# A change to a kernel

A Trainium2 kernel in raw Bass. Each change is traced through the code before it is run; then its result is given, and at the end why.

## The inputs

From the reference program:

~~~python
kernel_name = 'mk_adaln_d4_jaxref_r8_7465a9'
~~~

The reference program's inputs, by name, type and shape:

~~~text
L0_attn_hidden_states: float32 [1, 2048, 128]
L0_attn_w_dec_attn: float32 [128, 128]
L0_attn_w_out: float32 [128, 256]
L0_attn_b_out: float32 [128]
L0_ffn_w_r1: float32 [128, 32]
L0_ffn_b_r1: float32 [32]
L0_ffn_w_r2: float32 [32, 8]
L0_ffn_b_r2: float32 [8]
L0_ffn_w_h1: float32 [128, 32]
L0_ffn_b_h1: float32 [32]
L0_ffn_w_h2: float32 [32, 1]
L0_ffn_b_h2: float32 [1]
L0_ffn_expert_w1: float32 [8, 256, 64]
L0_ffn_expert_b1: float32 [8, 64]
L0_ffn_expert_w2: float32 [8, 64, 384]
L0_ffn_expert_b2: float32 [8, 384]
L0_ffn_w_s1: float32 [256, 64]
L0_ffn_b_s1: float32 [64]
L0_ffn_w_s2: float32 [64, 384]
L0_ffn_b_s2: float32 [384]
L0_ffn_shared_weight: float32 []
L0_ffn_w_f1: float32 [128, 256]
L0_ffn_b_f1: float32 [256]
L0_ffn_w_f2: float32 [256, 128]
L0_ffn_b_f2: float32 [128]
L0_ffn_integration_weight: float32 [128]
L0_ffn_mu: float32 [128]
L0_c: float32 [1, 128]
L0_wmod: float32 [128, 768]
L1_attn_w_qkv: float32 [384, 128]
L1_attn_w_out: float32 [128, 128]
L1_attn_b_out: float32 [128]
L1_attn_proj: float32 [8, 16, 128]
L1_ffn_w_in: float32 [512, 128]
L1_ffn_w_out: float32 [128, 256]
L1_ffn_w1: float32 [512, 128]
L1_ffn_w2: float32 [8, 128, 256]
L1_ffn_wg: float32 [2, 128]
L1_ffn_we: float32 [8, 128]
L1_ffn_gb: float32 [2]
L1_ffn_eb: float32 [8]
L1_c: float32 [1, 128]
L1_wmod: float32 [128, 768]
L2_attn_WQ: float32 [16, 8, 128]
L2_attn_WK: float32 [16, 8, 128]
L2_attn_WV: float32 [16, 8, 128]
L2_attn_WO: float32 [128, 128]
L2_attn_gamma: float32 [128]
L2_attn_beta: float32 [128]
L2_ffn_router_weight: float32 [128, 16]
L2_ffn_gate_up_proj: float32 [16, 128, 128]
L2_ffn_gate_up_proj_bias: float32 [16, 128]
L2_ffn_down_proj: float32 [16, 64, 128]
L2_ffn_down_proj_bias: float32 [16, 128]
L2_c: float32 [1, 128]
L2_wmod: float32 [128, 768]
L3_attn_Wz: float32 [128, 128]
L3_attn_bz: float32 [128]
L3_attn_Wx: float32 [128, 128]
L3_attn_bx: float32 [128]
L3_attn_WB: float32 [128, 16]
L3_attn_bB: float32 [16]
L3_attn_WC: float32 [128, 16]
L3_attn_bC: float32 [16]
L3_attn_Wdt: float32 [128, 128]
L3_attn_bdt: float32 [128]
L3_attn_A_log: float32 [128, 16]
L3_attn_Wout: float32 [128, 128]
L3_attn_bout: float32 [128]
L3_ffn_gate_w: float32 [128, 8]
L3_ffn_w1: float32 [8, 128, 512]
L3_ffn_w3: float32 [8, 128, 512]
L3_ffn_w2: float32 [8, 512, 128]
L3_c: float32 [1, 128]
L3_wmod: float32 [128, 768]
~~~

## The kernel

This version passes the check below. Parts that the changes do not touch are left out, as marked.

~~~python
import numpy as np
import concourse.bass as bass
from concourse import mybir
F32 = mybir.dt.float32
BF16 = mybir.dt.bfloat16
U32 = mybir.dt.uint32
ALU = mybir.AluOpType
ACT = mybir.ActivationFunctionType
AX = mybir.AxisListType
S, D, NT, NC, W = 2048, 128, 16, 4, 512
NJ = (2 * W + 8 * 127) // 128
SPEC = [
    ("c0", [("ident", 128), ("mask", 128), ("mask0", 128), ("block", 128), ("iota", 16), ("ind", 16), ("ccol", 4), ("pio", 1), ("three", 32)]),
# ... lines 14 to 19 left out
    ("l2", [("wq", 128), ("wqs", 128), ("wk", 128), ("wks", 128), ("wvr", 1024), ("wo2", 128), ("gam", 1), ("bet", 1),
            ("rw", 16), ("gup", 2048), ("gb", 8), ("ub", 8), ("dwn", 1024), ("dbn", 128)]),
    ("l3", [("wz", 128), ("bz", 1), ("wx", 128), ("bx", 1), ("wbc", 32), ("bbc", 32), ("wdt", 128), ("bdt", 1),
            ("alog", 16), ("wo3", 128), ("bo3", 128), ("gw", 8)]),
]
# ... lines 25 to 30 stand in the diff
class Tok:
    def __init__(self, key, n, t):
        self.key, self.n, self.t, self.first = key, n, t, self
class Buf:
    def __init__(self, ap, w=()):
        self.ap, self.w, self.last = ap, list(w), False
# ... lines 37 to 39 left out
class Queues:
    ENG = ["PE", "ACT", "DVE", "POOL", "SP"]
    LAT = {"PE": 205, "ACT": 190, "DVE": 150, "POOL": 160, "SP": 0}
    def __init__(self):
# ... lines 44 to 48 left out
        self.warm = 0.0
# ... lines 50 to 63 left out
    def emit(self, alt, deps):
# ... lines 65 to 70 left out
        eng, fn, cost, tset, dma = alt
        t = self.start(alt, deps)
        if eng == "ACT" and tset and self.tset not in tset:
            self.tset = tset[0]
# ... lines 75 to 81 stand in the diff
        for d in deps:
            if self.known[eng].get(d.key, 0) < d.n:
# ... lines 84 to 87 left out
        self.items[eng].append((sorted(need.items()), fn, key, by))
        self.free[eng] = t + (cost if not dma else 1050 if eng == "POOL" else 50)
        return Tok(key, self.count[key], t + cost + (0 if dma else self.LAT[eng]))
class Slots:
    def __init__(self, bufs):
        self.bufs, self.promised, self.n, self.line = list(bufs), 0, len(bufs), []
    def take(self, k):
        self.bufs.sort(key=lambda b: (b.last, max([x.t for x in b.w], default=0)))
        out, self.bufs = self.bufs[:k], self.bufs[k:]
        return out
    def give(self, b, toks):
        b.w = list(toks)
        self.bufs.append(b)
class Strand:
    def __init__(self, pri, gen):
        self.pri, self.gen, self.value, self.done = pri, gen, None, False
# ... lines 104 to 165 left out
def build(nc, x_d, cs_d, w3_d, pk, temps, out_d):
    from contextlib import ExitStack
    ctx = ExitStack()
    with ctx:
        def sb(name, shape, dt=F32):
            return ctx.enter_context(nc.sbuf_tensor(name, shape, dt))
        Q = Queues()
        G = {g: sb("g_" + g, [128, n]) for g, n in GROUP_COLS.items()}
        V = {}
        for g, items in SPEC:
            at = 0
            for name, n in items:
                V[name] = G[g][:, at:at + n]
                at += n
        xs = sb("xs", [128, NT, D])
        early = sb("early", [128, 4 * S])
# ... lines 182 to 190 stand in the diff
        gate7 = sb("gate7", [128, 128])
        mc = sb("mc", [128, 24])
        pc = sb("pc", [128, 64])
        Acol = sb("Acol", [128, 16])
        brow2 = sb("brow2", [128, 128])
        identb = sb("identb", [128, 128], BF16)
        oneb = sb("oneb", [128, 128], BF16)
        zerob = sb("zerob", [1, 128], BF16)
        carry2 = sb("carry2", [128, NC, 8])
        carry3 = sb("carry3", [128, NC, 16])
# ... lines 201 to 207 stand in the diff
        edge = sb("edge", [128, 16])
        smb = [sb(f"smb{c}", [128, 64], BF16) for c in range(NC)]
        slot = [sb(f"slot{c}", [128, 24], U32) for c in range(NC)]
        sx = [nc.dram_tensor(f"sx{c}", (NJ * 128, D), F32, kind="Internal").ap() for c in range(NC)]
        so = [nc.dram_tensor(f"so{c}", (NJ * 128, D), F32, kind="Internal").ap() for c in range(NC)]
        psum = [ctx.enter_context(nc.psum_tensor(f"ps{i}", [128, W], F32)) for i in range(8)]
# ... lines 214 to 220 stand in the diff
            return Op([("PE", fn, cost, None, None)], deps)
        def MM(chains, deps, passes=4, zero=True):
            cost = 0
            for out, prods in chains:
                cost += sum(max(passes * width(r) / 2.4, 27 * passes) + 3 for _, r in prods)
            def fn(e):
                for out, prods in chains:
                    for i, (l, r) in enumerate(prods):
                        last = e.matmul(out, l, r, start=(i == 0), stop=(i == len(prods) - 1))
                return last
            return PEop(fn, cost, deps)
        def MMadd(prods, deps, stop=False, start=False):
            cost = sum(4 * width(r) / 2.4 + 3 for _, _, r in prods)
            def fn(e):
# ... lines 235 to 237 left out
            return PEop(fn, cost, deps)
        def MMsum(prods, deps, left):
            at = []
# ... lines 241 to 243 left out
            def fn(e):
# ... lines 245 to 248 left out
        def TR(pairs, deps):
            def fn(e):
                for o, i in pairs:
                    last = e.transpose(o, i, V["ident"])
                return last
            return PEop(fn, len(pairs) * 107, deps)
        def AC(out, in_, func, deps, bias=0.0, scale=1.0, accum=None):
            f = getattr_act(func)
            def fn(e):
# ... lines 258 to 260 left out
            cost = 70 + width(out) / 1.2 + 93 * (sum(not isinstance(x, float) for x in (bias, scale)) + (accum is not None))
            return Op([("ACT", fn, cost, SETS.get(func), None)], deps)
        def vec(fn, out, deps, eng, n=None, rate=1.0, more=0):
# ... lines 264 to 273 left out
        def TT(out, a, b, op, deps, eng=("DVE",)):
            return vec(lambda e: e.tensor_tensor(out, a, b, op), out, deps, eng)
# ... lines 276 to 278 left out
        def CP(out, a, deps, eng=("DVE",)):
            return vec(lambda e: e.tensor_copy(out, a), out, deps, eng, rate=fast(out, a))
        def EV(out, a, deps):
            return Op([("ACT", lambda e: e.activation(out, a, ACT.Copy), 60 + width(out) / 1.2, None, None),
                       ("DVE", lambda e: e.tensor_copy(out, a), 68 + width(out) / 0.96, None, None)], deps)
# ... lines 284 to 291 left out
        def many(fns, n, deps, eng=("DVE",), more=0):
            def fn(e):
# ... lines 294 to 300 left out
        def three(parts, src, n, deps):
            a = yield vec(lambda e: e.tensor_copy(parts[0:96, :], src[0:96, :]), parts, deps, ("DVE",))
            for k in (64, 32):
                a = yield vec(lambda e, k=k: e.tensor_tensor(src[0:k, :], src[0:k, :], parts[0:k, :], ALU.subtract), parts, [a], ("DVE",))
                a = yield vec(lambda e, k=k: e.tensor_copy(parts[0:k, :], src[0:k, :]), parts, [a], ("DVE",))
            return a
# ... lines 307 to 312 left out
        BOTH = ("DVE", "POOL")
        take = lambda pool, k=1: ("take", pool, k)
        load = {}
        done = {}
        xt = [None] * NC
        hTt, Vt = [None] * NC, [None] * NC
        L0A_last, L0F_last, lent, begun = [], [], [], []
        c2t, c3t = {}, {}
        def tile4(b):
            return b.rearrange("p (t n) -> p t n", t=4)
        def tl(ap, i):
            return ap[:, i * 128:(i + 1) * 128]
        tbase = {}
        at = 0
# ... lines 327 to 349 left out
        def prep():
# ... lines 351 to 393 left out
            GT = yield take(TL, 3)
            for k, seg in enumerate((2, 5)):
# ... lines 396 to 401 left out
                t3 = yield STT(tile4(m.ap), ge, -1.0, tile4(bs[k].ap), ALU.add, ALU.mult, [t2] + m.w)
                t3 = yield TS(m.ap, m.ap, 0.25, None, ALU.max, None, [t3])
                t4 = yield STT(ge, ge, -1.0, tile4(m.ap), ALU.add, ALU.mult, [t3])
# ... lines 405 to 409 left out
            GB = lambda l: tl(GT[1].ap, l)
            ga, gb = done["G0"], done["G1"]
            done["gate0"] = yield CP(gate0[:, :], GA(0), [ga])
# ... lines 413 to 420 left out
            t5 = yield TS(pc[:, 25:26], V["iw"], 0.5, None, ALU.mult, None, [lf])
            done["f0c"] = [t1, t2, t3, t4, t5]
# ... lines 423 to 429 stand in the diff
                for half in range(2):
                    (b,) = yield take(PS)
# ... lines 432 to 434 left out
                    t2 = yield CP(CQ[:, o:o + 4, :], tile4(b.ap), [t])
                    PS.give(b, [t2])
                    ts.append(t2)
                    tw.append(t)
# ... lines 439 to 442 left out
            a = yield TT(V["wo1"], V["wo1"], GA(1), ALU.mult, [l1, ga], BOTH)
            b = yield TT(V["bo1"], V["bo1"], GA(1), ALU.mult, [l1, ga], BOTH)
            done["L1A"] = [a, b]
            used += [a, b]
            gw1, gw2 = tl(GT[2].ap, 0), tl(GT[2].ap, 1)
            h1 = yield TS(gw1, GB(1), 0.5, None, ALU.mult, None, [gb] + GT[2].w, BOTH)
            w = V["wou"].rearrange("p (k n) -> p k n", k=2)
            a = yield TT(w, w, gw1.unsqueeze(1).broadcast_to([128, 2, 128]), ALU.mult, [l1, h1], BOTH)
            w = V["w21"].rearrange("p (k n) -> p k n", k=16)
            b = yield TT(w, w, gw1.unsqueeze(1).broadcast_to([128, 16, 128]), ALU.mult, [l1, h1], ("POOL",))
            done["L1F"] = [a, b]
            used += [a, b]
            l2 = load["l2"]
            (p,) = yield take(PS)
            t = yield MM([(p.ap[:, 0:128], [(V["bet"].broadcast_to([128, 128]), V["wo2"])])], [l2] + p.w)
            t2 = yield TT(brow2[:, :], p.ap[:, 0:128], GA(2), ALU.mult, [t, ga])
            PS.give(p, [t2])
            t3 = yield STT(V["wo2"], V["wo2"], V["gam"], GA(2), ALU.mult, ALU.mult, [l2, t, ga])
            done["L2A"] = [t2, t3]
# ... lines 462 to 468 stand in the diff
            l3 = load["l3"]
            t1 = yield AC(Acol[:, :], V["alog"], "Exp", [l3])
            t2 = yield TS(Acol[:, :], Acol[:, :], -1.0, None, ALU.mult, None, [t1])
            t3 = yield TS(V["wo3"], V["wo3"], 0.5, None, ALU.mult, None, [l3], BOTH)
            t3 = yield TT(V["wo3"], V["wo3"], GA(3), ALU.mult, [t3, ga], BOTH)
            t4 = yield TT(V["bo3"], V["bo3"], GA(3), ALU.mult, [l3, ga], BOTH)
            t5 = yield TS(V["bz"], V["bz"], 0.5, None, ALU.mult, None, [l3], BOTH)
            done["L3A"] = [t2, t3, t4, t5]
            t6 = yield TS(gate7[:, :], GB(3), 0.5, None, ALU.mult, None, [gb], BOTH)
            done["L3F"] = [t6, l3]
# ... lines 479 to 525 left out
        def weights(c, E, oh, w, ts):
            s = sm[c]
            se = s[:, 300:300 + 4 * E].rearrange("p (t n) -> p t n", t=4)
            s2 = s[:, 364:364 + 4 * E].rearrange("p (t n) -> p t n", t=4)
            a = yield TT(se, oh[:, :, 0, :], w[:, 0, :].unsqueeze(2).broadcast_to([128, 4, E]), ALU.mult, ts)
            b = yield TT(s2, oh[:, :, 1, :], w[:, 1, :].unsqueeze(2).broadcast_to([128, 4, E]), ALU.mult, ts)
            a = yield TT(se, se, s2, ALU.add, [a, b])
            return se, a
        def project_out(c, a, t, w, ws):
# ... lines 535 to 537 left out
            t3 = yield TT(xc, tile4(p.ap), xc, ALU.add, [t2] + xt[c])
# ... lines 539 to 541 left out
        def turned(src, t):
            (p,) = yield take(PS)
            t2 = yield TR([(tl(p.ap, i), tl(src.ap, i)) for i in range(4)], t + p.w)
            TL.give(src, [t2])
            (o,) = yield take(TL)
            t3 = yield EV(o.ap, p.ap, [t2] + o.w)
            PS.give(p, [t3])
            return o, t3
        def bias_rows(c, row, t):
            xc = xs[:, 4 * c:4 * c + 4, :]
# ... lines 552 to 558 stand in the diff
            h = h.ap
            wd = load["a0"]
            p = yield take(PS, 3)
            t1 = yield MM([(p[0].ap, [(V["wdec"], h)])], [th, wd] + p[0].w)
            (qT,) = yield take(TL)
            tq = yield EV(qT.ap, p[0].ap, [t1] + qT.w)
            t2 = yield MM([(tl(p[1].ap, i), [(tl(h, i), V["w2o"])]) for i in range(4)], p[1].w + [th, wd])
            Vt[c] = yield EV(Vp[:, 4 * c:4 * c + 4, :], tile4(p[1].ap), [t2])
            t3 = yield MM([(tl(p[2].ap, i), [(tl(h, i), V["w1o"])]) for i in range(4)], p[2].w + [th, wd])
            (Bt,) = yield take(TL)
            tB = yield TT(tile4(Bt.ap), tile4(p[2].ap), V["brow0"].unsqueeze(1).broadcast_to([128, 4, 128]), ALU.add, [t3] + Bt.w)
# ... lines 570 to 574 left out
            def qtile(i):
# ... lines 576 to 579 left out
                parts = []
# ... lines 581 to 612 left out
                for j0 in range(0, nk, 4):
# ... lines 614 to 620 left out
                    def fn(e, pr=pr, first=j0 == 0, fin=js[-1] == nk - 1, o=o):
# ... lines 622 to 624 left out
                    t3 = yield PEop(fn, len(pr) * 216, [t2] + [Vt[j // 4] for j in js] + tw)
# ... lines 626 to 629 left out
                outs.append(a)
                last_pe.extend(last)
                PS.give(O, [a])
            yield from par([qtile(i) for i in range(4)], WIDE["L0A"])
# ... lines 634 to 636 left out
            a = yield TT(tile4(Bt.ap), tile4(Bt.ap), gate0[:, :].unsqueeze(1).broadcast_to([128, 4, 128]), ALU.mult,
                         [a, done["gate0"]], BOTH)
            xc = xs[:, 4 * c:4 * c + 4, :]
# ... lines 640 to 646 stand in the diff
                for i in range(16):
                    b = Buf(early[:, i * W:(i + 1) * W])
                    if i < 12:
                        lent.append(b)
# ... lines 651 to 658 stand in the diff
            I, tI, _ = yield from norm(c, 1, [])
            s = sm[c]
# ... lines 661 to 669 left out
            t = yield TT(lg, p.ap[:, 0:32].rearrange("p (t n) -> p t n", t=4),
                         V["br2"].unsqueeze(1).broadcast_to([128, 4, 8]), ALU.add, [t])
# ... lines 672 to 676 left out
            (X,) = yield take(TL)
            t = yield vec(lambda e: e.memset(X.ap, 0.0), X.ap, X.w, BOTH, rate=0.5)
            t = yield CP(tile4(X.ap).rearrange("p t (r n) -> p t r n", n=32)[:, :, 0:3, 0:16],
# ... lines 680 to 695 stand in the diff
            U, tU = [], []
            for k in range(2):
                (p,) = yield take(PS)
                t = yield TR([(tl(p.ap, i), uw[:, k, i:i + 1].broadcast_to([128, 128])) for i in range(4)], [tu] + p.w)
                (u,) = yield take(TL)
                t = yield EV(u.ap, p.ap, [t] + u.w)
                PS.give(p, [t])
                U.append(u)
                tU.append(t)
# ... lines 705 to 710 left out
            lastmask = []
            for it in range(2):
# ... lines 713 to 721 left out
                g, tg = [x[0] for x in gg], [x[1] for x in gg]
# ... lines 723 to 731 left out
                terr = yield TS(err.ap, I.ap, V["mu"], None, ALU.subtract, None, [tI, lf] + err.w, BOTH, rate=0.5)
                gfree = [[] for _ in range(4)]
                def variant(k, it=it, v=v, tv=tv, g=g, tg=tg, gs=gs, tgs=tgs, err=err, terr=terr, gfree=gfree):
                    ps = yield take(PS, 3 if it else 2)
                    cols = (0, 1, 2) if it else (1, 2)
                    if k < 0:
                        tp = []
                        for q, cc in zip(ps, cols):
                            t = yield MM([(q.ap, [(V["ws2"][0:65, 128 * cc:128 * cc + 128], gs.ap[0:65, :])])], tgs + [lf] + q.w)
                            tp.append(t)
                        TL.give(gs, tp)
# ... lines 743 to 754 stand in the diff
                                if m < 3 else PEop(
                                    lambda e, ps=ps, cols=cols, gm=gm: [e.matmul(q.ap, ew2[:, 3, 128 * cc:128 * cc + 128], gm.ap, start=False, stop=True)
                                                                        for q, cc in zip(ps, cols)][-1], 2560, [t, lf])
                            TL.give(gm, [t])
# ... lines 759 to 761 left out
                    if it:
                        (T,) = yield take(TL)
                        ta = yield AC(T.ap, ps[0].ap, "Tanh", [tp[0]] + T.w, scale=0.5)
# ... lines 765 to 774 left out
                    t = yield TT(A.ap, A.ap, err.ap, ALU.mult, [t, terr], BOTH)
# ... lines 776 to 816 left out
                for m in range(2):
# ... lines 818 to 822 left out
                    f.append(b)
                    tf.append(a2)
# ... lines 825 to 836 left out
                PS.give(ps[1], [t3])
                t = yield STT(r.ap, th_.ap, 1.0, r.ap, ALU.add, ALU.mult, [t2, t3])
# ... lines 839 to 845 stand in the diff
            (p,) = yield take(PS)
            t = yield TR([(tl(p.ap, i), tl(I.ap, i)) for i in range(4)], [t] + p.w)
            TL.give(I, [t])
            xc = xs[:, 4 * c:4 * c + 4, :]
# ... lines 850 to 865 stand in the diff
            yield from bias_rows(c, V["bo1"], done["L1A"] + [tx])
            (vx,) = yield take(VX)
            (p,) = yield take(PS)
            t = yield MM([(tl(p.ap, i), [(tl(h.ap, i), V["wv1"])]) for i in range(4)], [th, l1] + p.w)
            tv = [(yield EV(vx.ap[:, :, :, 0:16], p.ap.rearrange("p (t h n) -> p t h n", t=4, h=8), [t] + vx.w))]
# ... lines 871 to 901 left out
            tnd = yield from par([head(i) for i in range(8)], WIDE["L1A"])
# ... lines 903 to 906 left out
            for j in range(2):
# ... lines 908 to 911 left out
                for i in range(2):
                    b = yield TT(tl(o.ap, 2 * j + i).rearrange("p (n k) -> p n k", n=8), v4[:, i, :, 0:16],
                                 z[:, i, :].unsqueeze(2).broadcast_to([128, 8, 16]), ALU.mult, [a] + o.w)
                    to.append(b)
                PS.give(nd[j], to[-2:])
# ... lines 917 to 925 stand in the diff
            s = sm[c]
            (p,) = yield take(PS)
            t = yield MM([(p.ap[:, 10 * i:10 * i + 10], [(tl(h.ap, i), V["wge"])]) for i in range(4)], [th, l1] + p.w)
            lg = s[:, 52:92].rearrange("p (t n) -> p t n", t=4)
            t = yield TT(lg, p.ap[:, 0:40].rearrange("p (t n) -> p t n", t=4),
                         V["bge"].unsqueeze(1).broadcast_to([128, 4, 10]), ALU.add, [t])
# ... lines 932 to 942 left out
            te = yield TT(s[:, 448:480].rearrange("p (t a n) -> p t a n", t=4, a=2),
                          lg[:, :, 2:10].rearrange("p t (a n) -> p t a n", a=2),
                          pen.unsqueeze(3).broadcast_to([128, 4, 2, 4]), ALU.add, [t, b0, b1])
# ... lines 946 to 956 left out
            tse = yield TT(pe, pe, den.unsqueeze(2).broadcast_to([128, 4, 8]), ALU.mult, [t, d])
# ... lines 958 to 974 left out
            wt = done["L1F"]
            (p,) = yield take(PS)
            t = yield MM([(tl(p.ap, i), [(tl(sh[k][0].ap, i), wou[:, k, :]) for k in range(2)]) for i in range(4)],
                         [sh[0][1], sh[1][1]] + wt + p.w)
# ... lines 979 to 981 left out
            t = yield TT(xc, tile4(p.ap), xc, ALU.add, [t] + xt[c])
            PS.give(p, [t])
            def routed(i, tx=t):
                xi = xs[:, 4 * c + i, :]
                for half in range(2):
                    (p,) = yield take(PS)
                    t3 = yield MM([(p.ap, [(tl(hh[k][0].ap, i), w21[:, k, 512 * half:512 * half + 512]) for k in range(2)])],
                                  [hh[0][1], hh[1][1]] + wt + p.w)
                    for e in range(4):
                        tx = yield STT(xi, tl(p.ap, e), pe[:, i, 4 * half + e:4 * half + e + 1], xi, ALU.mult, ALU.add,
                                       [t3, tse, tx])
                    PS.give(p, [tx])
                return tx, t3
            rr = yield from par([routed(i) for i in range(4)], WIDE["routed"])
            fin, t3 = [x[0] for x in rr], [x[1] for x in rr]
# ... lines 997 to 1005 stand in the diff
            tc = []
            for k in range(2):
                a = yield DMA(cs[k].ap, cs_d[k, :, c * W:(c + 1) * W], f"d_cs{c}{k}", cs[k].w, 1 << 18)
                tc.append(a)
            h, th, tx = yield from norm(c, 4, [])
            yield from bias_rows(c, brow2[:, :], done["L2A"] + [tx])
            qk = []
            for a, b in (("wk", "wks"), ("wq", "wqs")):
                ps = yield take(PS, 2)
                t1 = yield MM([(ps[0].ap, [(V[a], h.ap)])], [th, l2] + ps[0].w)
                t2 = yield MM([(ps[1].ap, [(V[b], h.ap)])], [th, l2] + ps[1].w)
# ... lines 1017 to 1021 left out
                t = yield TT(r.ap, r.ap, r2.ap, ALU.add, [t1, t2], BOTH)
                TL.give(r2, [t])
                qk.append((r, t))
# ... lines 1025 to 1050 left out
            rr = yield from par([state(e) for e in range(8)], WIDE["L2A"])
# ... lines 1052 to 1062 left out
            t = yield TT(x3, R3d, nm.unsqueeze(2).broadcast_to([128, 64, 8]), ALU.add, [a] + xc.w)
            PS.give(R, [t])
            b = yield TT(sq.ap, xc.ap, xc.ap, ALU.mult, [t] + sq.w, BOTH)
# ... lines 1066 to 1068 left out
            b = yield AC(vs, vs, "Sqrt", [b])
            b = yield vec(lambda e: e.reciprocal(vs, vs), vs, [b], ("DVE",), rate=8)
            t = yield TT(x3, x3, vs.unsqueeze(2).broadcast_to([128, 64, 8]), ALU.mult, [t, b], BOTH)
# ... lines 1072 to 1080 stand in the diff
            s = sm[c]
            (p,) = yield take(PS)
            t = yield MM([(p.ap[:, 16 * i:16 * i + 16], [(tl(h.ap, i), V["rw"])]) for i in range(4)], [th, l2] + p.w)
            lg = s[:, 500:564].rearrange("p (t n) -> p t n", t=4)
            t = yield CP(lg, p.ap[:, 0:64].rearrange("p (t n) -> p t n", t=4), [t])
# ... lines 1086 to 1105 stand in the diff
            def expert(m):
# ... lines 1107 to 1117 stand in the diff
                PS.give(ps[1], [b])
                b = yield TS(u.ap, u.ap, -6.0, 8.0, ALU.max, ALU.min, [b], BOTH, rate=0.5)
                a2 = yield AC(T.ap, g.ap, "Tanh", [a] + T.w, scale=0.851)
                b = yield TT(u.ap, u.ap, ps[2].ap, ALU.mult, [b, t3])
                PS.give(ps[2], [b])
                a = yield STT(g.ap, T.ap, 1.0, g.ap, ALU.add, ALU.mult, [a2])
                TL.give(T, [a])
                a = yield TT(g.ap, g.ap, u.ap, ALU.mult, [a, b], BOTH)
                TL.give(u, [a])
                t = yield MMsum([(tl(Y.ap, i), tl(g.ap, i), dw[:, m, :]) for i in range(4)], [a, tY] + wt, left)
                TL.give(g, [t])
# ... lines 1129 to 1143 stand in the diff
            h, th, tx = yield from norm(c, 6, [])
            yield from bias_rows(c, V["bo3"], wt + [tx])
# ... lines 1146 to 1149 left out
            tbc = yield TT(bc, p.ap[:, 0:128].rearrange("p (t n) -> p t n", t=4),
                           V["bbc"].unsqueeze(1).broadcast_to([128, 4, 32]), ALU.add, [t])
            (X, BC) = yield take(TL, 2)
            t = yield CP(tile4(X.ap)[:, :, 0:96].rearrange("p t (r n) -> p t r n", n=32),
                         bc.unsqueeze(2).broadcast_to([128, 4, 3, 32]), [tbc] + X.w)
            t = yield TR([(tl(p.ap[0:96, :], i), tl(X.ap, i)[:, 0:96]) for i in range(4)], [t, tbc])
            t = yield EV(X.ap[0:96, :], p.ap[0:96, :], [t])
            PS.give(p, [t])
            bc3 = BC.ap.bitcast(BF16)[:, 0:W]
            tbc = yield from three(bc3, X.ap, W, [t, done["three"]] + BC.w)
            TL.give(X, [tbc])
# ... lines 1161 to 1179 left out
            def state(n):
# ... lines 1181 to 1196 left out
                t2 = yield MM([(p.ap, [(threeb[:, 16 + n:17 + n].broadcast_to([96, 128]), bc3)])], [tbc] + p.w, passes=1)
                tbl.append(t2)
# ... lines 1199 to 1202 left out
            def pair(n):
                ta, td, H, t = yield from state(n)
                ta2, td2, H2, t2 = yield from state(n + 1)
                t = yield TT(H.ap, H.ap, H2.ap, ALU.add, [t, t2], BOTH)
                TL.give(H2, [t])
                t = yield MMsum([(Y.ap, V["ident"], H.ap)], [t] + Y.w, left)
# ... lines 1209 to 1211 left out
            rr = yield from par([pair(n) for n in range(0, 16, 2)], WIDE["L3A"])
# ... lines 1213 to 1215 left out
            t = max((x[4] for x in rr), key=lambda x: x.n)
            t = yield STT(tz.ap, tz.ap, 1.0, Y.ap, ALU.add, ALU.mult, [t, tzt])
# ... lines 1218 to 1224 stand in the diff
            a = yield CP(smb[c][:, :], ohf, ts)
            (p,) = yield take(PS)
            def fn(e):
# ... lines 1228 to 1234 left out
            t = yield PEop(fn, 16 * 64, [a, done["oneb"]] + done["route"] + p.w)
            more = s[:, 300:332].rearrange("p (e n) -> p e n", e=8)
            rows, end, first = s[:, 332:340], s[:, 340:348], s[:, 348:356]
            a = yield TT(more, p.ap[:, 64:72].unsqueeze(2).broadcast_to([128, 8, 4]),
                         edge[:, 0:4].unsqueeze(1).broadcast_to([128, 8, 4]), ALU.is_gt, [t])
# ... lines 1240 to 1243 left out
            at = s[:, 364:428].rearrange("p (g n) -> p g n", g=8)
            b = yield TT(at, p.ap[:, 0:64].rearrange("p (g n) -> p g n", g=8), first.unsqueeze(1).broadcast_to([128, 8, 8]),
                         ALU.add, [b])
            PS.give(p, [b])
            b = yield TT(at, at, ohf.rearrange("p (g n) -> p g n", g=8), ALU.mult, [b])
            b = yield RED(s[:, 356:364], at, ALU.add, [b])
            b = yield CP(slot[c][:, 0:8], s[:, 356:364], [b])
            over = s[:, 490:490 + 8 * NJ].rearrange("p (j n) -> p j n", j=NJ)
            a = yield TT(over, end.unsqueeze(1).broadcast_to([128, NJ, 8]), edge[:, 0:NJ].unsqueeze(2).broadcast_to([128, NJ, 8]),
                         ALU.is_le, [a])
            a = yield RED(s[:, 428:428 + NJ], over, ALU.add, [a])
            a = yield TS(s[:, 428:428 + NJ], s[:, 428:428 + NJ], 7.0, 128.0, ALU.min, ALU.mult, [a])
# ... lines 1256 to 1262 stand in the diff
            s = sm[c]
            (p,) = yield take(PS)
            t = yield MM([(p.ap[:, 8 * i:8 * i + 8], [(tl(h.ap, i), V["gw"])]) for i in range(4)], [th] + wt + p.w)
            TL.give(h, [t])
            lg = s[:, 52:84].rearrange("p (t n) -> p t n", t=4)
            t = yield CP(lg, p.ap[:, 0:32].rearrange("p (t n) -> p t n", t=4), [t])
# ... lines 1269 to 1304 left out
            def expert(j):
# ... lines 1306 to 1334 left out
                if len(tout[q]) == left[q]:
# ... lines 1336 to 1339 left out
                    back.append(t)
            feed = yield ("spawn", [stream(), rows()])
            yield from par([expert(j) for j in range(NJ)], WIDE["L3F"])
# ... lines 1343 to 1345 left out
            for i in range(4):
                tt = []
                for k in range(2):
                    tt.append((yield GATHER(tl(r[k].ap, i), so[c], slot[c][:, 2 * i + k:2 * i + k + 1], f"d_g{c}{i}{k}", back + r[k].w, 1 << 16)))
                got.append(tt)
# ... lines 1351 to 1356 left out
                fin += a
            for k in range(2):
# ... lines 1359 to 1365 stand in the diff
            for b in lent:
                b.last = True
# ... lines 1368 to 1370 left out
            for i in range(4):
                R3.give(Buf(early[:, 3 * i * W:3 * (i + 1) * W]), [t for b in lent[3 * i:3 * i + 3] for t in b.w])
                R3.bufs[-1].sem = f"r3_{i}"
        decay = sb("decay_sb", [128, 1])
        def consts():
            load["decay"] = yield DMA(decay[:, :], pk["decay"], "d_decay", [], 512)
        def chunk(c):
            layers = (L0A, L0F, L1A, L1F, L2A, L2F, L3A, L3F)
            for layer in layers:
                yield ("rank", RANK[layers.index(layer)] + AGE * c)
                if layer is L3A:
                    begun.append(c)
                if layer is L2A:
# ... lines 1384 to 1388 left out
        def play(name, eng):
            for waits, fn, key, by in Q.items[name]:
                for k, n in waits:
                    eng.wait_ge(sems[k], n)
                fn(eng).then_inc(sems[key], by)
# ... lines 1394 to 1412 left out
def _laid_out(d):
# ... lines 1414 to 1416 left out
    A = {k: np.asarray(v) for k, v in d.items()}
# ... lines 1418 to 1434 left out
    F = lambda n: A["L0_ffn_" + n]
# ... lines 1436 to 1452 left out
    out["bf2"], out["iw"], out["mu"] = col(F("b_f2")), col(F("integration_weight")), col(F("mu"))
    wq = A["L1_attn_w_qkv"]
    out["wv1"] = wq[256:].T
    out["wo1"], out["bo1"] = A["L1_attn_w_out"].T, rows(A["L1_attn_b_out"])
    F = lambda n: A["L1_ffn_" + n]
    out["win"], out["w11"] = F("w_in").T, F("w1").T
    out["wou"] = F("w_out").T.reshape(2, 128, 128).transpose(1, 0, 2).reshape(128, 256)
    out["w21"] = F("w2").transpose(2, 0, 1).reshape(2, 128, 8, 128).transpose(1, 0, 2, 3).reshape(128, 2048)
    out["wge"] = np.concatenate([F("wg"), F("we")]).T
    out["bge"] = np.concatenate([rows(F("gb")), rows(F("eb"))], 1)
    F = lambda n: A["L2_attn_" + n]
    swap = p ^ 1
    for n, k in (("wq", "WQ"), ("wk", "WK")):
        m = F(k).reshape(128, 128)
        out[n], out[n + "s"] = m.T, m[swap].T
    out["wvr"] = np.repeat(F("WV").transpose(2, 1, 0).reshape(128, 128), 8, axis=1)
    out["wo2"] = F("WO")
    out["gam"], out["bet"] = col(F("gamma")), col(F("beta"))
    F = lambda n: A["L2_ffn_" + n]
    out["rw"] = F("router_weight")
    out["gup"] = F("gate_up_proj").transpose(1, 0, 2).reshape(128, 2048)
# ... lines 1474 to 1480 stand in the diff
    out["bbc"] = np.concatenate([rows(F("bB")), rows(F("bC"))], 1)
    out["wdt"], out["bdt"], out["alog"] = F("Wdt"), col(F("bdt")), F("A_log")
    out["wo3"], out["bo3"] = F("Wout"), rows(F("bout"))
    out["gw"] = A["L3_ffn_gate_w"]
    packs = {}
    for g, items in SPEC:
        cols = []
        for name, n in items:
            a = np.asarray(out[name], f)
            assert a.shape[1] == n, (name, a.shape, n)
            if a.shape[0] < 128:
                a = np.concatenate([a, np.zeros((128 - a.shape[0], n), f)])
            cols.append(a)
        packs["p_" + g] = np.ascontiguousarray(np.concatenate(cols, 1))
    packs["t_wmod"] = np.ascontiguousarray(np.concatenate([A[f"L{l}_wmod"] for l in range(4)], 1))
    packs["t_wqkv"] = np.ascontiguousarray(wq.reshape(24, 16, 128).transpose(1, 0, 2).reshape(16, 3072))
    packs["t_proj"] = np.ascontiguousarray(A["L1_attn_proj"].transpose(1, 0, 2).reshape(16, 1024))
    F = lambda n: A["L3_ffn_" + n]
    packs["w3"] = np.ascontiguousarray(np.concatenate(
        [F("w1"), F("w3"), F("w2").reshape(8, 4, 128, 128).transpose(0, 2, 1, 3).reshape(8, 128, 512)], 2))
    packs["x"] = np.ascontiguousarray(A["L0_attn_hidden_states"])
# ... lines 1502 to 1524 left out
~~~

## The check

Each version is built for the chip and then run in the instruction-level simulator with its race detector on. The run must end, and the outputs must be finite and agree with the reference within bounds. A version can fail by a data race, a semaphore race, a deadlock, NaN or inf, wrong values, a read of memory that it has not written, or a refusal by the build. The simulator fills memory that was never written with NaN and refuses most reads of bytes that still belong to an earlier tile.

## Change 1, to the kernel above

~~~diff
--- before.py
+++ after.py
@@ -25,6 +25,7 @@
 TEMP = [("wmod", 4 * 768), ("wqkv", 24 * 128), ("proj", 8 * 128)]
 GROUP_COLS = {g: sum(n for _, n in items) for g, items in SPEC}
 WIDE = {"L0A": 2, "mask": 3, "L0F": 2, "L1A": 3, "swiglu": 3, "routed": 3, "L2A": 3, "L2F": 2, "L3A": 3, "L3F": 3}
+ROOM = {"L0A": 6, "L0F": 27, "L1A": 17, "L1F": 7, "L2A": 8, "L2F": 9, "L3A": 13, "L3F": 11}
 RANK = [0, 1, 2, 3, 4, 5, 6, 7]
 AGE = 0.01
 NEAR = 1
@@ -75,7 +76,7 @@
         if eng == "PE":
             if t - self.free["PE"] > 2000:
                 self.warm = 0.0
-            slow = min(cost, max(0.0, (3000 - self.warm) / 2))
+            slow = min(cost, max(0.0, (4000 - self.warm) / 2))
             self.warm += cost + slow
             cost += slow
         need = {}
@@ -182,9 +183,8 @@
         hT0 = early[:, 0:S]
         Vp = early[:, S:2 * S].rearrange("p (n d) -> p n d", n=NT)
         S_buf = [early[:, 2 * S:3 * S], early[:, 3 * S:4 * S]]
-        mask_sb = sb("maskb", [128, 8, W], BF16)
         vext = [sb(f"vext{i}", [128, 4, 8, 17]) for i in range(2)]
-        NTILE = 35
+        NTILE = 38
         tiles = sb("tiles", [128, NTILE * W])
         CQ = sb("CQ", [128, 16, 128])
         gate0 = sb("gate0", [128, 128])
@@ -201,7 +201,7 @@
         sm = [sb(f"sm{c}", [128, 620]) for c in range(NC)]
         sm0 = [sb(f"sma{i}", [128, 12]) for i in range(NT)]
         smu = [sb(f"smu{c}", [128, 32], U32) for c in range(NC)]
-        ohb_sb = sb("ohb", [128, W], BF16)
+        pickb = sb("pickb", [96, 1024], BF16)
         eb2 = sb("eb2", [96, 768], BF16)
         threeb = sb("threeb", [96, 32], BF16)
         trib = sb("trib", [128, 128], BF16)
@@ -214,7 +214,6 @@
         PS = Slots([Buf(p[:, :]) for p in psum])
         TL = Slots([Buf(tiles[:, i * W:(i + 1) * W]) for i in range(NTILE)])
         SR = Slots([Buf(s) for s in S_buf])
-        MK = Slots([Buf(mask_sb[:, :, :])])
         R3 = Slots([])
         VX = Slots([Buf(v[:, :, :, :]) for v in vext])
         def PEop(fn, cost, deps):
@@ -423,7 +422,8 @@
             a = yield CP(threeb[:, :], V["three"][0:96, :], [lc])
             at = sum(n for _, n in SPEC[2][1][:[k for k, _ in SPEC[2][1]].index("eb2a")])
             done["eb2"] = yield from three(eb2[:, :], G["f0"][0:96, at:at + 768], 768, [lf])
-            done["three"] = a
+            done["three"] = yield CP(pickb[:, :].rearrange("p (e n) -> p e n", e=16),
+                                     V["three"][0:96, 0:16].unsqueeze(2).broadcast_to([96, 16, 64]), [a])
             yield ("until", lambda: "tmp" in load)
             ts = []
             for k in range(2):
@@ -462,7 +462,7 @@
             h2 = yield TS(gw2, GB(2), 0.5, None, ALU.mult, None, [gb] + GT[2].w)
             w = V["dwn"].rearrange("p (k n) -> p k n", k=8)
             a = yield TT(w, w, gw2.unsqueeze(1).broadcast_to([128, 8, 128]), ALU.mult, [l2, h2], ("POOL",))
-            b = yield TT(V["dbn"][0:16, :], V["dbn"][0:16, :], GB(2)[0:16, :], ALU.mult, [l2, gb])
+            b = yield TT(V["dbn"][64:80, :], V["dbn"][64:80, :], GB(2)[64:80, :], ALU.mult, [l2, gb])
             c = yield TS(V["ub"], V["ub"], 1.0, None, ALU.add, None, [l2], BOTH)
             done["L2F"] = [a, b, c]
             used += [t2, t3, a, b]
@@ -552,7 +552,7 @@
             a = yield TT(xc, xc, row.unsqueeze(1).broadcast_to([128, 4, 128]), ALU.add, t + xt[c], ("POOL",))
             xt[c] = [a]
         def L0A(c):
-            yield ("reserve", TL, 4 + 2 * WIDE["L0A"])
+            yield ("reserve", TL, ROOM["L0A"])
             yield ("until", lambda: xt[c] is not None and "a0" in load and "mc" in done and "half" in done and "gate0" in done)
             h, th, _ = yield from norm(c, 0, None)
             hTt[c] = th
@@ -640,7 +640,7 @@
             a = yield TT(xc, xc, tile4(Bt.ap), ALU.add, [a] + xt[c], BOTH)
             TL.give(Bt, [a])
             xt[c] = [a]
-            TL.promised -= 4 + 2 * WIDE["L0A"]
+            TL.promised -= ROOM["L0A"]
             L0A_last.append(last + outs)
             if len(L0A_last) == NC:
                 after = [t for ts in L0A_last for t in ts]
@@ -651,8 +651,7 @@
                     TL.give(b, after)
                 TL.n += 16
         def L0F(c):
-            (mk,) = yield take(MK)
-            yield ("reserve", TL, 12 + 5 * WIDE["L0F"])
+            yield ("reserve", TL, ROOM["L0F"])
             yield ("until", lambda: "f0c" in done and "identb" in done and "gcol" in done and "eb2" in done)
             lf = load["f0"]
             fc = done["f0c"]
@@ -680,16 +679,19 @@
                          s[:, 160:224].rearrange("p (t n) -> p t n", t=4).unsqueeze(2).broadcast_to([128, 4, 3, 16]), ts + [t])
             t = yield TR([(tl(p.ap, i), tl(X.ap, i)) for i in range(4)], [t] + p.w)
             TL.give(X, [t])
-            tob = yield EV(ohb_sb[:, :], p.ap, [t] + mk.w)
+            mk = yield take(TL, 5)
+            halves = [b.ap.bitcast(BF16)[:, 512 * q:512 * q + 512] for b in mk for q in range(2)]
+            ohb = halves[8]
+            tob = yield EV(ohb, p.ap, [t] + mk[4].w)
             PS.give(p, [tob])
             tm = {}
             def mask(k, m):
                 if True:
                     (p,) = yield take(PS)
                     sel = [identb[0:16, 8 * k + 2 * m + q:8 * k + 2 * m + q + 1].broadcast_to([16, 64]) for q in range(2)]
-                    t = yield MM([(p.ap[64 * q:64 * q + 64, :], [(sel[q], ohb_sb[0:16, :])]) for q in range(2)],
+                    t = yield MM([(p.ap[64 * q:64 * q + 64, :], [(sel[q], ohb[0:16, :])]) for q in range(2)],
                                  [tob, done["identb"]] + p.w, passes=1)
-                    tm[k, m] = yield EV(mk.ap[:, 4 * k + m, :], p.ap, [t] + mk.w)
+                    tm[k, m] = yield EV(halves[4 * k + m], p.ap, [t] + mk[2 * k + m // 2].w)
                     PS.give(p, [tm[k, m]])
                     return t
             tohb = yield from par([mask(k, m) for k in range(2) for m in range(4)], WIDE["mask"])
@@ -743,12 +745,12 @@
                     else:
                         for q, cc in zip(ps, cols):
                             at = 384 * k + 128 * cc
-                            t = yield PEop(lambda e, q=q, at=at: e.matmul(q.ap, eb2[:, at:at + 128], ohb_sb[0:96, :], start=True, stop=False),
+                            t = yield PEop(lambda e, q=q, at=at: e.matmul(q.ap, eb2[:, at:at + 128], ohb[0:96, :], start=True, stop=False),
                                            216, [tob, done["eb2"]] + q.w)
                             lastmask.append(t)
                         for m in range(4):
                             (gm,) = yield take(TL)
-                            t = yield TT(gm.ap, g[m].ap, mk.ap[:, 4 * k + m, :], ALU.mult, [tg[m], tm[k, m]] + gm.w, BOTH)
+                            t = yield TT(gm.ap, g[m].ap, halves[4 * k + m], ALU.mult, [tg[m], tm[k, m]] + gm.w, BOTH)
                             gfree[m].append(t)
                             lastmask.append(t)
                             t = yield MMadd([(q.ap, ew2[:, m, 128 * cc:128 * cc + 128], gm.ap) for q, cc in zip(ps, cols)], [t, lf], stop=False) \
@@ -839,7 +841,8 @@
                 TL.give(th_, [t])
                 tI = yield TT(I.ap, I.ap, r.ap, ALU.add, [t, tI, a, tx], BOTH)
                 TL.give(r, [tI])
-            MK.give(mk, lastmask + tohb)
+            for b in mk:
+                TL.give(b, lastmask + tohb)
             for u in U:
                 TL.give(u, list(tA))
             t = yield TS(I.ap, I.ap, pc[:, 18:19], None, ALU.mult, None, [tI, done["gcol"]], BOTH, rate=0.5)
@@ -850,16 +853,14 @@
             t = yield TT(xc, tile4(p.ap), xc, ALU.add, [t] + xt[c])
             PS.give(p, [t])
             xt[c] = [t]
-            TL.promised -= 12 + 5 * WIDE["L0F"]
+            TL.promised -= ROOM["L0F"]
             L0F_last.append(t)
             if len(L0F_last) == NC:
                 for i in range(8):
                     TL.give(Buf(G["f0"][:, i * W:(i + 1) * W]), L0F_last)
-                for i in range(4):
-                    TL.give(Buf(mask_sb[:, 2 * i:2 * i + 2, :].rearrange("p a n -> p (a n)").bitcast(F32)), L0F_last)
-                TL.n += 12
+                TL.n += 8
         def L1A(c):
-            yield ("reserve", TL, 2 + 3 * WIDE["L1A"])
+            yield ("reserve", TL, ROOM["L1A"])
             yield ("until", lambda: "L1A" in done and "CQ" in done)
             l1 = load["l1"]
             h, th, tx = yield from norm(c, 2, [])
@@ -917,9 +918,9 @@
             oT, t = yield from turned(o, to)
             t = yield from project_out(c, oT.ap, [t], V["wo1"], done["L1A"])
             TL.give(oT, [t])
-            TL.promised -= 2 + 3 * WIDE["L1A"]
+            TL.promised -= ROOM["L1A"]
         def L1F(c):
-            yield ("reserve", TL, 7)
+            yield ("reserve", TL, ROOM["L1F"])
             yield ("until", lambda: "L1F" in done)
             l1 = load["l1"]
             h, th, tx = yield from norm(c, 3, [])
@@ -997,9 +998,9 @@
             TL.give(hh[0][0], t3)
             TL.give(hh[1][0], t3)
             xt[c] = fin
-            TL.promised -= 7
+            TL.promised -= ROOM["L1F"]
         def L2A(c):
-            yield ("reserve", TL, max(8, 4 + WIDE["L2A"]))
+            yield ("reserve", TL, ROOM["L2A"])
             yield ("until", lambda: "L2A" in done)
             l2 = load["l2"]
             cs = yield take(TL, 2)
@@ -1072,9 +1073,9 @@
             oT, t = yield from turned(xc, [t])
             t = yield from project_out(c, oT.ap, [t], V["wo2"], done["L2A"])
             TL.give(oT, [t])
-            TL.promised -= max(8, 4 + WIDE["L2A"])
+            TL.promised -= ROOM["L2A"]
         def L2F(c):
-            yield ("reserve", TL, 2 + 4 * WIDE["L2F"])
+            yield ("reserve", TL, ROOM["L2F"])
             yield ("until", lambda: "L2F" in done)
             l2 = load["l2"]
             h, th, tx = yield from norm(c, 5, [])
@@ -1086,20 +1087,26 @@
             PS.give(p, [t])
             oh, w, ts = yield from topk(c, 16, lg, t)
             se, tse = yield from weights(c, 16, oh, w, ts)
+            (X, SP) = yield take(TL, 2)
+            t = yield CP(tile4(X.ap)[:, :, 0:96].rearrange("p t (r n) -> p t r n", n=16),
+                         se.unsqueeze(2).broadcast_to([128, 4, 6, 16]), [tse] + X.w)
             (p,) = yield take(PS)
-            t = yield TR([(tl(p.ap[0:16, :], i), se[:, i, :]) for i in range(4)], [tse] + p.w)
-            (sT,) = yield take(TL)
-            tsT = yield EV(sT.ap[0:16, :], p.ap[0:16, :], [t] + sT.w)
-            PS.give(p, [tsT])
+            t = yield TR([(tl(p.ap[0:96, :], i), tl(X.ap, i)[:, 0:96]) for i in range(4)], [t] + p.w)
+            t = yield EV(X.ap[0:96, :], p.ap[0:96, :], [t])
+            PS.give(p, [t])
+            parts = SP.ap.bitcast(BF16)[:, 0:W]
+            tsp = yield from three(parts, X.ap, W, [t] + SP.w)
+            parts = parts[0:96, :]
             wt = done["L2F"]
             (Y,) = yield take(PS)
             def fn(e):
                 e.matmul(Y.ap, zerob[:, :], zerob[:, 0:1].broadcast_to([1, W]), start=True, stop=False)
                 for i in range(4):
-                    x = e.matmul(tl(Y.ap, i), tl(sT.ap[0:16, :], i), V["dbn"][0:16, :], start=False, stop=False)
+                    x = e.matmul(tl(Y.ap, i), tl(X.ap[64:80, :], i), V["dbn"][64:80, :], start=False, stop=False)
                 return x
-            t = yield PEop(fn, 1100, [tsT, done["zerob"]] + wt + Y.w)
-            TL.give(sT, [t])
+            t = yield PEop(fn, 1100, [tsp, done["zerob"]] + wt + Y.w)
+            TL.give(X, [t])
+            tpick = []
             gu = V["gup"].rearrange("p (e f a) -> p e f a", e=16, a=2)
             dw = V["dwn"].rearrange("p (k n) -> p k n", k=8)
             tY = t
@@ -1107,11 +1114,9 @@
                 ps = yield take(PS, 3)
                 t1 = yield MM([(ps[0].ap, [(gu[:, 2 * m:2 * m + 2, :, 0], h.ap)])], [th, l2] + ps[0].w)
                 t2 = yield MM([(ps[1].ap, [(gu[:, 2 * m:2 * m + 2, :, 1], h.ap)])], [th, l2] + ps[1].w)
-                (g, T, u, x) = yield take(TL, 4)
-                t3 = yield CP(x.ap.rearrange("p (t a n) -> p t a n", t=4, a=2),
-                              se[:, :, 2 * m:2 * m + 2].unsqueeze(3).broadcast_to([128, 4, 2, 64]), [tse] + x.w, BOTH)
-                t3 = yield TR([(tl(ps[2].ap, i), tl(x.ap, i)) for i in range(4)], [t3] + ps[2].w)
-                TL.give(x, [t3])
+                (g, T, u) = yield take(TL, 3)
+                t3 = yield MM([(ps[2].ap, [(pickb[:, 128 * m:128 * m + 128], parts)])], [tsp, done["three"]] + ps[2].w, passes=1)
+                tpick.append(t3)
                 a = yield TS(g.ap, ps[0].ap, V["gb"][:, m:m + 1], 7.0, ALU.add, ALU.min, [t1, l2] + g.w)
                 PS.give(ps[0], [a])
                 b = yield AC(u.ap, ps[1].ap, "Identity", [t2] + wt + u.w, bias=V["ub"][:, m:m + 1])
@@ -1129,15 +1134,16 @@
                 return t2, t
             left = [8, 0]
             rr = yield from par([expert(m) for m in range(8)], WIDE["L2F"])
+            TL.give(SP, tpick)
             TL.give(h, [x[0] for x in rr])
             t = max((x[1] for x in rr), key=lambda x: x.n)
             xc = xs[:, 4 * c:4 * c + 4, :]
             t = yield TT(xc, tile4(Y.ap), xc, ALU.add, [t] + xt[c])
             PS.give(Y, [t])
             xt[c] = [t]
-            TL.promised -= 2 + 4 * WIDE["L2F"]
+            TL.promised -= ROOM["L2F"]
         def L3A(c):
-            yield ("reserve", TL, 4 + 3 * WIDE["L3A"])
+            yield ("reserve", TL, ROOM["L3A"])
             yield ("until", lambda: "L3A" in done)
             l3 = load["l3"]
             wt = done["L3A"]
@@ -1218,7 +1224,7 @@
             PS.give(Y, [t])
             t = yield from project_out(c, tz.ap, [t], V["wo3"], wt)
             TL.give(tz, [t])
-            TL.promised -= 4 + 3 * WIDE["L3A"]
+            TL.promised -= ROOM["L3A"]
         def places(c, oh, ts):
             s = sm[c]
             ohf = s[:, 160:224]
@@ -1256,7 +1262,7 @@
             a = yield TS(slot[c][:, 8:8 + NJ], s[:, 428:428 + NJ], V["pio"], None, ALU.add, None, [a])
             return b, a
         def L3F(c):
-            yield ("reserve", TL, 9 + WIDE["L3F"])
+            yield ("reserve", TL, ROOM["L3F"])
             yield ("until", lambda: "L3F" in done)
             wt = done["L3F"]
             h, th, tx, xn, txn = yield from norm(c, 7, [], keep=True)
@@ -1359,7 +1365,7 @@
                 TL.give(r[k], fin)
             ov = out_d.rearrange("a (n p) d -> p (a n) d", p=128)
             yield DMA(ov[:, 4 * c:4 * c + 4, :], xs[:, 4 * c:4 * c + 4, :], "d_out", fin, 1 << 18)
-            TL.promised -= 9 + WIDE["L3F"]
+            TL.promised -= ROOM["L3F"]
         def ring3():
             yield ("until", lambda: begun)
             yield ("reserve", TL, 12)
@@ -1474,7 +1480,7 @@
     gub = F("gate_up_proj_bias")
     out["gb"], out["ub"] = gub[:, 0::2].reshape(8, 128).T, gub[:, 1::2].reshape(8, 128).T
     out["dwn"] = F("down_proj").reshape(8, 128, 128).transpose(1, 0, 2).reshape(128, 1024)
-    out["dbn"] = F("down_proj_bias")
+    out["dbn"] = np.concatenate([np.zeros((64, 128), f), F("down_proj_bias")])
     F = lambda n: A["L3_attn_" + n]
     out["wz"], out["bz"], out["wx"], out["bx"] = F("Wz"), col(F("bz")), F("Wx"), col(F("bx"))
     out["wbc"] = np.concatenate([F("WB"), F("WC")], 1)
~~~

### Trace

1. Hunks in order.
- `ROOM` replaces the reservation formulas.
- The warm-up constant 3000 becomes 4000.
- `mask_sb` and its `MK` pool go, and `NTILE` goes 35 to 38.
- `ohb_sb` becomes `pickb` [96,1024] bf16, filled in `prep` under `done["three"]`.
- The `dbn` scaling moves to partitions 64:80.
- L0F takes five TL tiles, viewed as ten bf16 halves, for eight masks and `ohb`. It returns them with `lastmask + tohb`.
- The end of L0F adds 8 tiles instead of 12.
- L2F builds `X`, `SP` and `parts`, reads its bias matmul from rows 64:80, and replaces four transposes per expert by one bf16 matmul.
- The packer prepends 64 zero rows to `dbn`.

2. The warm-up constant enters only `cost`, the estimate that orders strands. Waits come from `deps` through `need` and `known`, so a different order still carries its waits.

3. Space per partition: the masks free 8*512*2 = 8192 bytes and `ohb_sb` frees 1024. Three tiles add 6144 and `pickb` adds 2048. The net is 1024 bytes less, so SBUF still fits.

4. Mask indexing. `halves` runs b outer, q inner, so half j lies in tile j//2. Mask (0,0) is half 0 in mk[0], (0,3) is half 3 in mk[1], and (1,3) is half 7 in mk[3]. The dependency index `2 * k + m // 2` gives 0, 1 and 3. `ohb = halves[8]` is the first half of mk[4], and its write waits on `mk[4].w`. Half 9 is never read. Each bitcast tile has 1024 bf16 columns, and 512*1+512 = 1024 stays in bounds.

5. Could a mask tile be reused while still read? The readers are the `gm` multiplies and the `eb2` matmuls, both appended to `lastmask`, plus the mask matmuls on `ohb`, returned as `t` into `tohb`. `for b in mk: TL.give(b, lastmask + tohb)` hands all of them to the next owner. The mask writes come before those multiplies through `tm[k, m]`.

6. Dropping `MK` lets two chunks run L0F together. What did it protect? Only `mask_sb` and `ohb_sb`, both now per chunk. Printed scratch such as `s = sm[c]` is indexed by chunk, while `identb`, `eb2` and `pc` are only read there. Two such chunks need 54 tiles, and 38+16 = 54 once all of L0A is finished.

7. Reservations. L0F: 12+10 was the old figure, and five more makes 27. L2F: `h`, `SP` and two experts of three tiles make 8, and 9 are reserved; earlier `h`, `X` and `SP` make 3. L0A falls from 8 to 6: `qT` and `Bt` are printed, and the tile takes of `qtile` are left out. L3F falls from 12 to 11, and its `expert` body is left out as well. L1A rises from 11 to 17, which is harmless against n = 54. Four L0A chunks need 24 of 38, so all can be admitted together; a first L0F needs the others at 11 or less, which arrives when they finish. No printed line shows a cycle, but the two smaller figures cannot be fully verified.

8. Returned tiles: 38+16+8 = 62. `TL.n += 8` matches `for i in range(8)` over `G["f0"]`. The `lent` tiles are collected as before.

9. `pickb`: `[96, 0:16]` is expanded by 64 into 16*64 = 1024 columns. Its copy depends on `a`, the `threeb` copy, so a wait on the new `done["three"]` also covers `threeb`. The contents of `three` are packed in unseen lines, but L3A uses it over three repeats of 32 rows with column 16+n for row 16+n. Column e therefore selects rows e, 32+e and 64+e.

10. L2F rows. `X` columns 0:96 hold six repeats of 16 experts, so transposed row 16r+e is expert e. After `three`, parts rows 64:96 hold the high piece, 32:64 the middle and 0:32 the low one. The 64 columns of expert e in `pickb` pick e, 32+e and 64+e, all expert e; the duplicates at 16+e are not picked. For m=0, output partitions 0:64 are expert 0 and 64:128 expert 1; for m=3, experts 6 and 7; for m=7, experts 14 and 15. That equals the old transposed `x`, with token columns in the same i*128+p order.

11. Ordering in L2F. The transpose reads `X` before the EV overwrites it, by `[t]`. `three` waits on EV and `SP.w`. Each expert matmul waits on `tsp`, `done["three"]` and `ps[2].w`. `SP` is given back with all eight `tpick` tokens. `X` is given back after the bias matmul, which waits on `tsp`, the last Vector step. Columns 96:128 of each tile block are not read by the transposes, so no unwritten bytes enter there.

12. Bias values. `three` subtracts only on rows 0:64 and 0:32, so `X[64:80]` still holds the full fp32 weights of experts 0 to 15. The packer puts the bias at rows 64:80 (64+16 = 80, padded to 128), and the scaling uses `GB(2)[64:80, :]`. `GB(3)` is used over all 128 partitions for `gate7`, so those rows exist. `f` serves later in the same function with no definition between, so it is already bound.

13. Operand legality: both fp32 operands start at partition 64 with K=16, a legal 32-row position. But `fn` first issues the K=1 `zerob` matmul from partition 0 into `Y`, then the K=16 ones from partition 64 into the same bank. The Trainium skill's PSUM page says that two TensorE writes from different row tiles of one tiling mode into one bank and quadrant can collide. Both shapes would fit a 32-row tile, and no wait stands between them. Previously both began at row 0. Whether they get 32-row tiles here, or whether the simulator flags two in-order PE writes, no printed line settles. This remains an open hazard.

14. Accumulation: `zerob` with `start=True` covers 128 partitions and 512 columns of `Y`. The later matmuls use `start=False` and complete in issue order, as the skill's TensorE page states. The sum is zero plus bias plus experts, so values hold. The picked gate is a sum of three bf16 pieces, close to fp32. The expert matmul is 96x128 by 96x512, one bank.

15. Weighing: data flow, slots, space and values close. The riskiest new access is the row-64 bias matmul into `Y` after the row-0 seed. Its data order is closed by `[tsp, done["zerob"]] + wt + Y.w` and in-order matmul completion, while the row-tile collision stays possible and would be met first as a bank conflict. Behind it stand the smaller L0A and L3F reservations, as a deadlock. The forecast is a pass, with that reserve.

Verdict before the run: it passes the check (chance of passing: 66 in 100).

### Result

The version failed with a data race.

~~~text
PsumBankConflict: PSUM bank conflict (core 0): PE WRITE(ps0) and the earlier PE WRITE(ps0) both use PSUM bank 0, partitions 0-31, and nothing orders them: the earlier instruction is PE instruction #1698 and engine PE is only synchronized with PE instructions through #1693. PSUM collision: two Tensor Engine matmuls from different row tiles (stationary operands at SBUF partitions 0 and 64, tiling mode 32x128) write the same PSUM bank quadrant (partitions 0-127 and 0-127) without ordering. The PE array runs different row tiles of one tiling mode concurrently; on trn2 this is NRT error 1004 (PSUM_COLLISION) at 4 or more fp32 columns per matmul and silently wrong sums at 1-2 columns.
Prior Instruction I-2376 :  PE Matmult wait:S[s_DVE]>=1112 out=[dt.float32@ps0_set:[[512, 128], [1, 512]]] in=[dt.bfloat16@zerob_set:[[128, 1], [0, 512]], dt.bfloat16@zerob_set:[[128, 1], [1, 128]]] start_tensor_calc=True stop_tensor_calc=False tile_size=(32, 128) tile_position=(0, 0) 
Current Instruction I-2377 :  PE Matmult out=[dt.float32@ps0_set:[[512, 128], [1, 128]]] in=[dt.float32@g_l2_set+318242:[[4898, 16], [1, 128]], dt.float32@tiles_set+1245696:[[19456, 16], [1, 128]]] start_tensor_calc=False stop_tensor_calc=False tile_size=(32, 128) tile_position=(64, 0) 
~~~

## Trying a fix

Step 13 found this: the earlier I-2376 is the `zerob` seed at tile_position (0, 0), and the current I-2377 is the first `dbn` matmul at (64, 0). Both are 32x128 writes of `ps0`; PE is synchronized only through #1693, before #1698.

~~~diff
--- before.py
+++ after.py
@@ -1103,5 +1103,5 @@
                 e.matmul(Y.ap, zerob[:, :], zerob[:, 0:1].broadcast_to([1, W]), start=True, stop=False)
                 for i in range(4):
-                    x = e.matmul(tl(Y.ap, i), tl(X.ap[64:80, :], i), V["dbn"][64:80, :], start=False, stop=False)
+                    x = e.matmul(tl(Y.ap, i), tl(X.ap[0:96, :], i), V["dbn"][0:96, :], start=False, stop=False)
                 return x
             t = yield PEop(fn, 1100, [tsp, done["zerob"]] + wt + Y.w)
~~~

With 96 rows from partition 0, the bias matmuls leave the 32-row mode and share no mode with the seed. The added `X` rows are written and finite after `three`; the packer makes `dbn` rows 0:64 and 80:96 zero, so the sum is unchanged. No space or slot count moves. The remaining risks are a check on the switch of tiling mode and the smaller L0A and L3F reservations; a pass is likelier. Chance of passing: 82 in 100.

The patched version passed the check.

The run confirms that the conflict is gone and that the `ROOM` figures caused no deadlock under this check; the patched version was not run on a chip. It cures the fault: seed and bias matmuls are no longer row tiles of one mode. Nothing of the change is given up. The bias matmuls now also read `X` rows 0:64 and 80:96, and correct values rest on those rows being finite and on the zero rows of `dbn` there.

## Why change 1 failed

The deciding rule comes from the message and from the Trainium skill's PSUM page: different row tiles of one tiling mode must not write one bank and quadrant at once. Before the change `sT.ap[0:16, :]`, `V["dbn"][0:16, :]` and the seed all started at partition 0, so they shared a row tile and queue order was enough.

A chip would be harmed: the page reports error 1004 at 4 or more fp32 columns, measured on trn2, and these matmuls write 512 and 128 columns. This kernel on a chip: not run.

The trace in hindsight. Step 13 found the exact pair and the rule, then left it an "open hazard" on the ground that "no printed line settles" whether 32-row tiles are used. The shapes were printed: `zerob` is `[1, 128]` and the bias operands span 64:80, so contractions of 1 and 16 rows start at 0 and 64. The skill's TensorE page takes the row position from the start partition, and its PSUM page gives the measured collision. `fn` has no wait between the two calls, so the pair recurs in every L2F chunk.

Step 14 leaned on in-order completion of matmuls, and step 15 used it to call the data order closed, while it left the row-tile collision possible. That order does not keep row tiles apart: the measured error occurs between two TensorE writes. Step 15 then ranked the conflict first and still forecast a pass.

Step 7's reserve, deadlock from the smaller L0A and L3F figures, did not come about: the patched version leaves `ROOM` as it was, and it passed.

To carry over. When a change moves a small-contraction matmul to other SBUF partitions, compare its start partition with every other unsynchronized matmul into the same PSUM bank and quadrant, zero seeds included; different row tiles of one tiling mode need a wait or an explicit drain, a common row position, another mode, or separate banks or quadrants.
